# A change to a kernel

A Trainium2 kernel in raw Bass. Each change is traced through the code before it is run; then its result is given, and at the end why.

## The inputs

From the reference program:

~~~python
kernel_name = 'mk_seq_postln_d1_jaxref_r8_8ce2a7'
~~~

The reference program's inputs, by name, type and shape:

~~~text
L0_attn_x: float32 [8, 256, 256]
L0_attn_Wq1: float32 [256, 256]
L0_attn_Wq2: float32 [256, 256]
L0_attn_Wk: float32 [256, 256]
L0_attn_Wv: float32 [256, 256]
L0_attn_Wlam: float32 [256, 16]
L0_attn_Wo: float32 [256, 256]
L0_ffn_router_weight: float32 [8, 256]
L0_ffn_sh_gate: float32 [1024, 256]
L0_ffn_sh_up: float32 [1024, 256]
L0_ffn_sh_down: float32 [256, 1024]
L0_ffn_r_gate: float32 [128, 256]
L0_ffn_r_up: float32 [128, 256]
L0_ffn_r_down: float32 [256, 128]
~~~

## The kernel

This version passes the check below. Parts that the changes do not touch are left out, as marked.

~~~python
from contextlib import ExitStack
import concourse.bass as bass
from concourse import mybir
P = 128
B, T, D = 8, 256, 256
HEADS = 16
HEAD_DIM = D // HEADS
QHEADS = 2 * HEADS
INTER, MOE_INTER, ROUTED = 1024, 128, 8
TT = T // P
DK = D // P
FF_UNITS = (INTER + MOE_INTER) // P
SHARED_UNITS = INTER // P
QK_BLOCKS = 3 * D // P
Q_BLOCKS = 2 * D // P
QK_JOBS = QK_BLOCKS // 2
Q_JOBS = Q_BLOCKS // 2
BLOCK_HEADS = P // HEAD_DIM
PROJ_COLS = 4 * D + HEADS
Q_PARTS = (0, 0, 0, 1, 1, 2)
K_PARTS = (0, 1, 2, 0, 1, 0)
SLOTS = len(Q_PARTS)
STACK_LOADS = 2 * SLOTS
STACK_ROWS = SLOTS * HEAD_DIM
# ... lines 25 to 30 stand in the diff
SCALE_STEPS = 4
SCALE_GROUP, SCALE_UNIT = 3, 2
LAST_STEPS = 3
V_COLS = 32
RING = 3
STACKS = 2
X_SLOTS = 3
REST_SLOTS = 2
HALF = P // 2
Q_TILES = T // HALF
KEY_BLOCKS = D // P
# ... lines 42 to 50 stand in the diff
FF_SCORES = {0: 4, 2: 5, 4: 6}
PROJ_CHUNKS = QK_JOBS + 1
SEAM_UNITS = 2
W_PROJ = PROJ_CHUNKS
W_OUT = W_PROJ + 1
W_ROUTER = W_OUT + 1
SCALE = float(HEAD_DIM) ** -0.5
NEG = -3.0e38
EPS = 1e-5
F32 = mybir.dt.float32
F32R = mybir.dt.float32r
BF16 = mybir.dt.bfloat16
# ... lines 63 to 68 stand in the diff
            return ctx.enter_context(nc.sbuf_tensor(name, shape, dt))
        def sem(name):
            return ctx.enter_context(nc.semaphore(name))
        scratch = nc.dram_tensor("qk_parts_dram", [3, HEAD_DIM, BLOCK_HEADS, QK_JOBS, 2 * T], BF16, kind="Internal").ap()
        wp_hi, wp_lo = sb("wp_hi", [P, DK, PROJ_COLS], F32R), sb("wp_lo", [P, DK, PROJ_COLS], F32R)
        wo_hi, wo_lo = sb("wo_hi", [P, DK, D], F32R), sb("wo_lo", [P, DK, D], F32R)
        wg_hi, wg_lo = sb("wg_hi", [P, DK, 2 * FF_UNITS * P], F32R), sb("wg_lo", [P, DK, 2 * FF_UNITS * P], F32R)
        wd_hi, wd_lo = sb("wd_hi", [P, FF_UNITS, D], F32R), sb("wd_lo", [P, FF_UNITS, D], F32R)
        wr_hi, wr_lo = sb("wr_hi", [P, DK, P], F32R), sb("wr_lo", [P, DK, P], F32R)
        ident = sb("ident", [P, P])
        ident_b = sb("ident_b", [P, P], BF16)
        mask_b = sb("mask_b", [P, HALF], BF16)
# ... lines 81 to 84 left out
        q_stacks = [sb(f"q_stack{k}", [P, BLOCK_HEADS, Q_JOBS, 2 * T], BF16) for k in range(STACKS)]
        k_stacks = [sb(f"k_stack{k}", [P, BLOCK_HEADS, KEY_BLOCKS, T], BF16) for k in range(STACKS)]
# ... lines 87 to 89 left out
        neg_max = sb("neg_max", [P, HEADS, Q_TILES])
# ... lines 91 to 95 left out
        y2 = sb("y2", [P, D])
        yT_hi, yT_lo = sb("yT_hi", [P, DK, T], F32R), sb("yT_lo", [P, DK, T], F32R)
        xz = [sb(f"xz{k}", [P, TT, D]) for k in range(X_SLOTS)]
        x1T_hi, x1T_lo = sb("x1T_hi", [P, DK, T], F32R), sb("x1T_lo", [P, DK, T], F32R)
        ln_stats = sb("ln_stats", [P, 2, TT, 6])
        ln_mv = sb("ln_mv", [P, 2, TT, 2])
# ... lines 102 to 107 stand in the diff
        logitT = sb("logitT", [ROUTED, T])
        top8 = sb("top8", [P, TT, 8])
        comb = sb("comb", [P, 6, TT])
        mlp_out = sb("mlp_out", [P, 2 * TT, D])
# ... lines 112 to 114 left out
        wo_raw, wr_raw = xz[1][:, :, :], xz[2][:, :, 0:P]
        gu_cols = 2 * FF_UNITS * P
        yv_cols = GROUPS * T
        GU_PIECES = ((1, slice(0, gu_cols), prob_flat[:, DK * PROJ_COLS:DK * PROJ_COLS + gu_cols]),
                     (0, slice(0, yv_cols), yv[:, :, :].rearrange("p g t -> p (g t)")),
                     (0, slice(yv_cols, gu_cols), mlp_out[:, RING, 0:gu_cols - yv_cols]))
        DOWN_PIECES = ((slice(0, RING), mlp_out[:, 0:RING, :]), (slice(RING, 2 * RING), gate_t[:, :, :]),
# ... lines 122 to 127 stand in the diff
        ybank = [ctx.enter_context(nc.psum_tensor(f"ybank{k}", [P, 512], F32)) for k in range(2)]
# ... lines 129 to 134 stand in the diff
        wg_loaded = [sem(f"wg{n}_loaded") for n in range(len(GU_PIECES))]
        wd_loaded = [sem(f"wd{n}_loaded") for n in range(len(DOWN_PIECES))]
        parts_stored = [sem(f"parts{p}_stored") for p in range(3)]
        stack_loaded, max_loaded, out_stored = sem("stack_loaded"), sem("max_loaded"), sem("out_stored")
        consts_made, const_step = sem("consts_made"), sem("const_step")
        w_hi_done, w_lo_done = sem("w_hi_done"), sem("w_lo_done")
        mlp_w_hi_done, mlp_w_lo_done = sem("mlp_w_hi_done"), sem("mlp_w_lo_done")
# ... lines 142 to 147 stand in the diff
        y1_full, y2_full, y1_done, y2_done, y_done = (sem(n) for n in ("y1_full", "y2_full", "y1_done", "y2_done", "y_done"))
        yT_full, yT_hi_done, yT_lo_done, wo_full, z1_done = (sem(n) for n in ("yT_full", "yT_hi_done", "yT_lo_done", "wo_full", "z1_done"))
        x1_done, x1T_full, x1T_hi_done, x1T_lo_done = (sem(n) for n in ("x1_done", "x1T_full", "x1T_hi_done", "x1T_lo_done"))
        attn_step = sem("attn_step")
        norm1_scale, norm2_scale = sem("norm1_scale"), sem("norm2_scale")
        last_scale = sem("last_scale")
        gu_full, gate_th_done, gate_done, h_done, h_hi_done, h_lo_done = (sem(n) for n in ("gu_full", "gate_th_done", "gate_done", "h_done", "h_hi_done", "h_lo_done"))
        logitT_full, logitT_done, logit_full, top_done, top_exp_done = (sem(n) for n in ("logitT_full", "logitT_done", "logit_full", "top_done", "top_exp_done"))
        shared_full, routed_full, z2_shared_done, z2_done, out_done = (sem(n) for n in ("shared_full", "routed_full", "z2_shared_done", "z2_done", "out_done"))
        shared_copied, routed_copied = sem("shared_copied"), sem("routed_copied")
        last_shared_full, last_routed_full, last_shared_added, last_norm_step = (sem(n) for n in ("last_shared_full", "last_routed_full", "last_shared_added", "last_norm_step"))
        router_step, norm2_step = sem("router_step"), sem("norm2_step")
        ATTN_STEPS = 1 + 3 * TT + NORM1_STEPS
        def is_first(b):
            return b == 0
        def rest_slot(b, n):
            return rest[:, (b * QK_JOBS + n) % REST_SLOTS, :]
        def s_job(u):
# ... lines 166 to 171 stand in the diff
            return ap.rearrange("p (h i t) -> p h i t", h=2, i=Q_TILES)
        def part_order(p, n):
            view = "p (i h t) -> p h i t" if n < Q_JOBS else "p (h i t) -> p h i t"
            return parts[:, p, n, :].rearrange(view, h=2, i=Q_TILES)
        def qk_bank(b, n):
            return (ybank[0], ybank[1], misc if is_first(b) else ybank[0])[n]
        block = ctx.enter_context(nc.Block())
        @block.sync
        def _(sp):
            def load_xt(b):
                if not is_first(b):
                    sp.wait_ge(xt_hi_done, b)
                    sp.wait_ge(xt_lo_done, b)
                sp.dma_start(xt_raw[:, :, :], xT[b].rearrange("(k p) t -> p k t", p=P)).then_inc(xt_loaded, 16)
# ... lines 186 to 188 left out
            def store_parts(b, jobs):
                for n in jobs:
                    for p in range(3):
                        store_part(b, n, p)
            def load_stacks(b):
                if b >= STACKS:
                    sp.wait_ge(t_full, (b - STACKS + 1) * T_UNITS)
                for p in range(3):
                    sp.wait_ge(parts_stored[p], (b + 1) * (16 * QK_JOBS))
                    for s in range(SLOTS):
                        rows = slice(s, STACK_ROWS, SLOTS)
# ... lines 200 to 203 left out
            def load_max(b):
                for p, made in enumerate((max_h_done, max_l_done)):
                    sp.wait_ge(made, b + 1)
                    sp.dma_start(q_stacks[b % STACKS][STACK_ROWS + p:STACK_ROWS + p + 1, :, :, :], max_parts[:, p, :]).then_inc(max_loaded, 16)
            def load_x(b):
                if b >= X_SLOTS:
                    sp.wait_ge(out_stored, (b - X_SLOTS + 1) * 16)
                elif b > 0:
                    sp.wait_ge(w_lo_done, W_ROUTER)
                sp.dma_start(xz[b % X_SLOTS][:, :, :], x[b].rearrange("(t p) d -> p t d", p=P)).then_inc(x_loaded, 16)
# ... lines 214 to 219 stand in the diff
                    store_parts(i + 1, range(QK_JOBS))
                if i + 2 < B:
                    load_xt(i + 2)
                load_max(i)
                if has_next:
                    load_stacks(i + 1)
                if is_first(i):
                    for n, (units, raw) in enumerate(DOWN_PIECES):
                        sp.dma_start(raw, w_down.rearrange("(n p) d -> p n d", p=P)[:, units, :]).then_inc(wd_loaded[n], 16)
                if has_last:
                    store_out(i - 2)
            load_xt(0)
            for c in range(PROJ_CHUNKS):
                cols = proj_chunk(c)
                sp.dma_start(wp_raw[:, :, cols], w_proj[:, cols].rearrange("(k p) n -> p k n", p=P)).then_inc(wp_loaded[c], 16)
# ... lines 235 to 246 stand in the diff
            for t in range(TT):
                sp.wait_ge(out_done, (B - 1) * TT + t + 1)
                sp.dma_start(out[B - 1, t * P:(t + 1) * P, :], xz[(B - 1) % X_SLOTS][:, t, :]).then_inc(out_stored, 16)
# ... lines 250 to 269 stand in the diff
                pool.affine_select(out=half, in_=half, compare_op=ALU.is_ge, fill=NEG, base=0,
# ... lines 271 to 276 stand in the diff
            def rest_part(b, n):
                pool.wait_ge(qk_raw_done, (b - 1) * QK_JOBS + n + 1)
                pool.wait_ge(qk_h_done, b * QK_JOBS + n + 1)
                raw = psum_order(rest_slot(b, n))
                pool.tensor_tensor(raw, raw, part_order(0, n), ALU.subtract).then_inc(qk_rest_done, 1)
            def first_scale(b):
                base = b * SCALE_STEPS
# ... lines 284 to 292 left out
            def second_scale(b):
# ... lines 294 to 296 left out
                pool.tensor_scalar(ln_t[:, 1, 0, :], ln_mv[:, 1, :, 1], 1.0, EPS, ALU.mult, ALU.add).then_inc(norm2_scale, 1)
                pool.wait_ge(norm2_scale, 2 * b + 1)
                pool.tensor_tensor(ln_t[:, 1, 1, :], ln_t[:, 1, 0, :], minus_half[:, :], ALU.pow).then_inc(norm2_scale, 1)
            def third_part(b, n):
                if not is_first(b):
# ... lines 302 to 310 stand in the diff
                    pool.tensor_tensor(h_lo[:, n, :], h_full[:, n % RING, :], h_hi[:, n, :].bitcast(F32),
                                       ALU.subtract).then_inc(h_lo_done, 1)
            def causal(b, groups):
                for g in groups:
                    first = prob[:, g % RING, 0:2, 0:T].rearrange("p x (i c) -> p x i c", i=2)
                    last = prob[:, g % RING, 2, :].rearrange("p (x i c) -> p x i c", x=2, i=2)
                    for units, v in ((2, first), (3, last)):
                        pool.wait_ge(exp_done, b * T_UNITS + 3 * g + units)
                        pool.affine_select(out=v, in_=v, compare_op=ALU.is_ge, fill=0.0, base=0,
                                           pattern=[[0, 2], [HALF, 2], [0, 2], [1, HALF]], channel_multiplier=-1).then_inc(causal_done, 1)
# ... lines 321 to 329 left out
            def iteration(i, has_next, has_prev, has_last):
# ... lines 331 to 353 left out
                if has_prev:
                    h_rests(i - 1, range(FF_Y0, FF_UNITS))
                if is_first(i):
                    for n, (units, raw) in enumerate(DOWN_PIECES):
# ... lines 358 to 363 stand in the diff
            h_rests(B - 1, range(SCALE_UNIT))
            second_scale(B - 2)
            h_rests(B - 1, range(SCALE_UNIT, FF_UNITS))
            for t in range(TT):
                one = slice(t, t + 1)
# ... lines 369 to 371 left out
                pool.tensor_scalar(ln_t[:, 1, 0, one], ln_mv[:, 1, t, 1:2], 1.0, EPS, ALU.mult, ALU.add).then_inc(last_scale, 1)
                pool.wait_ge(last_scale, 2 * t + 1)
                pool.tensor_tensor(ln_t[:, 1, 1, one], ln_t[:, 1, 0, one], minus_half[:, one], ALU.pow).then_inc(last_scale, 1)
        @block.scalar
        def _(act):
            def copy(o, i):
                return nc.scalar.activation(o, i, ACT.Copy)
# ... lines 379 to 384 stand in the diff
                copy(rest_slot(b, n), qk_bank(b, n)[:, :]).then_inc(qk_raw_done, 1)
            def first_part(b, n):
                act.wait_ge(qk_full, b * QK_JOBS + n + 1)
                if not is_first(b):
                    act.wait_ge(parts_stored[0], b * (16 * QK_JOBS))
                copy(part_order(0, n), psum_order(qk_bank(b, n)[:, :])).then_inc(qk_h_done, 1)
            def second_part(b, n):
                act.wait_ge(qk_rest_done, b * QK_JOBS + n + 1)
                if not is_first(b):
                    act.wait_ge(parts_stored[1], b * (16 * QK_JOBS))
                copy(part_order(1, n), psum_order(rest_slot(b, n))).then_inc(qk_m_done, 1)
# ... lines 396 to 399 left out
            def max_first(b):
                act.wait_ge(maxT_full, b + 1)
                if not is_first(b):
                    act.wait_ge(max_loaded, b * (16 * MAX_PARTS))
                copy(max_parts[:, 0, :], misc[0:HEADS * Q_TILES, 0:P]).then_inc(max_h_done, 1)
            def exps(b, g, units=range(3)):
                for u in units:
                    act.wait_ge(t_full, b * T_UNITS + 3 * g + u + 1)
                    if u == 0 and g >= RING:
                        act.wait_ge(pv_full, b * GROUPS + g - RING + 1)
                    act.activation(prob[:, g % RING, u, :], ring[u][:, :], ACT.Exp, scale=SCALE).then_inc(exp_done, 1)
# ... lines 411 to 417 stand in the diff
            def h_first(b, n):
                act.wait_ge(h_done, b * FF_UNITS + n + 1)
                copy(h_hi[:, n, :], h_full[:, n % RING, :]).then_inc(h_hi_done, 1)
# ... lines 421 to 428 left out
            def first_norm(b):
                act.wait_ge(norm1_scale, (b + 1) * SCALE_STEPS)
                z = xz[b % X_SLOTS]
                for t in range(TT):
                    act.activation(z[:, t, :], z[:, t, :], ACT.Identity, bias=ln_shift[:, t:t + 1],
                                   scale=ln_t[:, 0, 1, t:t + 1]).then_inc(x1_done, 1)
# ... lines 435 to 456 left out
            def iteration(i, has_next, has_prev, has_last):
# ... lines 458 to 480 left out
                if has_prev:
                    router_exp(i - 1)
                    mlp_units(i - 1, (FF_FIRST,))
                max_first(i)
# ... lines 485 to 491 stand in the diff
                    gate_tanh(i - 1, FF_SCORES[0])
                for g in range(1, GROUPS):
                    exps(i, g)
                    if has_prev and g in FF_SCORES:
# ... lines 496 to 510 left out
                if has_next:
                    values(i + 1, 1)
            def split_weight(hi, raw, loaded, done=w_hi_done):
                act.wait_ge(loaded, 16)
                copy(hi, raw).then_inc(done, 1)
# ... lines 516 to 535 stand in the diff
            x1T_first(B - 1)
            router(B - 1, ybank[1])
            mlp_units(B - 1, range(1))
# ... lines 539 to 542 left out
        def _(pe):
# ... lines 544 to 547 left out
            def qk_job(b, n):
                if n == 0:
                    pe.wait_ge(xt_hi_done, b + 1)
                    pe.wait_ge(xt_lo_done, b + 1)
                if is_first(b):
                    pe.wait_ge(w_hi_done, n + 1)
                    pe.wait_ge(w_lo_done, n + 1)
                elif n == QK_JOBS - 1:
                    pe.wait_ge(qk_raw_done, (b - 1) * QK_JOBS + 1)
                    pe.wait_ge(qk_h_done, b * QK_JOBS + 1)
# ... lines 558 to 563 stand in the diff
                    pe.wait_ge(y2_done, (b - 1) * TT)
                for h in range(2):
                    f = slice((2 * n + h) * P, (2 * n + h + 1) * P)
                    for k in range(DK):
                        mm = product(qk_bank(b, n)[:, h * T:(h + 1) * T], wp_hi[:, k, f], wp_lo[:, k, f],
                                     xt_hi[:, k, :], xt_lo[:, k, :], k == 0, k == DK - 1)
                mm.then_inc(qk_full, 1)
            def v_job(b, t):
                q = slice(t * P, (t + 1) * P)
                w = slice(3 * D, PROJ_COLS)
                for k in range(DK):
                    mm = product(ring[1 + t][:, 0:D + HEADS], xt_hi[:, k, q], xt_lo[:, k, q], wp_hi[:, k, w], wp_lo[:, k, w],
                                 k == 0, k == DK - 1)
                mm.then_inc(v_full, 1)
            def keys_of(b, rows, n, tokens):
                block, row = divmod(n, BLOCK_HEADS)
                return k_stacks[b % STACKS][rows, row, block, tokens]
            def q_pair(b, rows, n, columns):
                block, row = divmod(n, BLOCK_HEADS)
                return q_stacks[b % STACKS][rows, row, block, columns]
            def s_unit(b, u):
                if u == 0:
                    if not is_first(b):
                        pe.wait_ge(exp_done, b * T_UNITS - RING + 1)
# ... lines 588 to 594 stand in the diff
                pe.matmul(o[:, :, keys - HALF:keys], ident_b[:, :], mask_b[:, :].unsqueeze(1).to_broadcast([P, len(columns), HALF]),
                          start=True, stop=False, skip_group_check=True)
                rows = slice(0, STACK_ROWS)
                for j, c in enumerate(columns):
                    row, block = spot(c)
# ... lines 600 to 607 stand in the diff
                mm.then_inc(maxT_full, 1)
# ... lines 609 to 616 stand in the diff
                        n = 2 * g + u
                        mm = pe.matmul(ring[u][:, :], keys_of(b, rows, n, slice(0, P)), q_pair(b, rows, n, slice(0, 2 * T)), start=True, stop=True)
                    else:
                        for j in range(2):
                            n = 2 * g + j
                            mm = pe.matmul(ring[u][:, j * T:(j + 1) * T], keys_of(b, rows, n, slice(P, T)), q_pair(b, rows, n, slice(T, 2 * T)),
                                           start=True, stop=True)
                    mm.then_inc(t_full, 1)
# ... lines 625 to 676 left out
            def x1T_job(b):
                pe.wait_ge(yT_lo_done, b + 1)
                for t in range(TT):
                    pe.wait_ge(x1_done, b * TT + t + 1)
                    for k in range(DK):
                        mm = pe.transpose(misc[:, k * T + t * P:k * T + (t + 1) * P], xz[b % X_SLOTS][:, t, k * P:(k + 1) * P], ident[:, :])
                mm.then_inc(x1T_full, 1)
            def gu_units(b, units, router_first=True):
                for n in units:
# ... lines 686 to 694 left out
                            pe.wait_ge(top_done, (b + 1) * TT)
                        else:
                            pe.wait_ge(z2_shared_done, b)
# ... lines 698 to 704 stand in the diff
                            mm = product(ff[n % 2][:, j * T:(j + 1) * T], wg_hi[:, k, f], wg_lo[:, k, f], x1T_hi[:, k, :], x1T_lo[:, k, :],
                                         k == 0, k == DK - 1)
                    mm.then_inc(gu_full, 1)
            def router_job(b, bank=ff[0]):
# ... lines 709 to 715 left out
                for k in range(DK):
                    mm = product(bank[:, 0:T], wr_hi[:, k, :], wr_lo[:, k, :], x1T_hi[:, k, :], x1T_lo[:, k, :], k == 0, k == DK - 1)
# ... lines 718 to 731 left out
            def shared_chunk(b, c, bank=ff[1]):
# ... lines 733 to 736 left out
                mm = down(bank, t, range(n, n + half), 0, SHARED_UNITS - 1)
                if c == DOWN_CHUNKS - 1:
                    mm.then_inc(shared_full, 1)
            def routed_job(b, bank=ff[0]):
# ... lines 741 to 743 left out
                for t in range(TT):
                    mm = down(bank, t, range(SHARED_UNITS, FF_UNITS), SHARED_UNITS, FF_UNITS - 1)
                mm.then_inc(routed_full, 1)
            def first_scores(b):
                pe.wait_ge(stack_loaded, (b + 1) * (16 * STACK_LOADS))
                for u in range(SEAM_UNITS):
# ... lines 750 to 759 stand in the diff
                        qk_job(i + 1, QK_AT.index(u))
                    if has_last and u in SHARED_AT:
                        shared_chunk(i - 2, SHARED_AT.index(u))
                    if has_prev and u == X1T_AT:
# ... lines 764 to 768 left out
                    if has_prev and u == LOGIT_AT:
                        logit_job(i - 1)
                if has_prev:
                    gu_units(i - 1, (FF_FIRST,))
# ... lines 773 to 778 stand in the diff
                        t_group(i, g)
                    if g in FF_SCORES and has_prev:
                        gu_units(i - 1, (FF_SCORES[g],))
                    if g >= 2:
                        pv_group(i, g - 2, has_next)
# ... lines 784 to 789 left out
                if has_next:
                    v_job(i + 1, 0)
                yT_job(i)
                if has_next:
                    v_job(i + 1, 1)
                    first_scores(i + 1)
# ... lines 796 to 806 stand in the diff
                shared_chunk(B - 2, c)
            routed_job(B - 2, ring[1])
            x1T_job(B - 1)
# ... lines 810 to 822 left out
        def _(dve):
# ... lines 824 to 838 left out
            def split_xt(b):
                dve.wait_ge(xt_hi_done, b + 1)
                dve.tensor_tensor(xt_lo[:, :, :], xt_raw[:, :, :], xt_hi[:, :, :].bitcast(F32), ALU.subtract).then_inc(xt_lo_done, 1)
            def qk_rest(b, n):
                dve.wait_ge(qk_h_done, b * QK_JOBS + n + 1)
                if n >= REST_SLOTS:
# ... lines 845 to 855 stand in the diff
            def mlp_unit(b, n):
                dve.wait_ge(gate_th_done, b * FF_UNITS + n + 1)
                dve.scalar_tensor_tensor(gate_t[:, n % RING, :], gate_t[:, n % RING, :], 1.0, ff[n % 2][:, 0:T], ALU.add,
                                         ALU.mult).then_inc(gate_done, 1)
                dve.wait_ge(gate_done, b * FF_UNITS + n + 1)
                if n >= RING:
                    dve.wait_ge(h_lo_done, b * FF_UNITS + n - RING + 1)
# ... lines 863 to 867 left out
            def normalize_y(b, t, step, settle):
                def heads(bank):
# ... lines 870 to 939 left out
            def last_tile(t, step, settle):
# ... lines 941 to 943 left out
                dve.tensor_tensor(z, last_shared[t][:, t * D:(t + 1) * D], z, ALU.add).then_inc(last_shared_added, 1)
# ... lines 945 to 947 left out
                step(dve.scalar_tensor_tensor(z, last_routed[t][:, t * D:(t + 1) * D], comb[:, 5, one], z, ALU.mult, ALU.add))
                settle()
                step(dve.bn_stats(ln_stats[:, 1, t, :], z))
                settle()
# ... lines 952 to 957 stand in the diff
                norm2 = stepper(norm2_step, (i - 2) * LN_STEPS)
# ... lines 959 to 969 stand in the diff
                            x1T_second(i - 1)
                        if u - 1 == LOGIT_AT:
                            router_top(i - 1, router_steps[0])
# ... lines 973 to 978 stand in the diff
                        mlp_unit(i - 1, n)
                        if n == FF_MAX[0]:
                            router_sum(i - 1, *router_steps)
                if has_prev:
# ... lines 983 to 989 stand in the diff
                    if has_last:
                        if g == 0:
                            second_norm_start(i - 2, *norm2)
                        elif g == SCALE_GROUP + 2:
# ... lines 994 to 998 left out
                if has_prev:
                    mlp_unit(i - 1, FF_Y1)
                yT_second(i)
                if i + 1 < B:
                    for u in range(SEAM_UNITS):
# ... lines 1004 to 1026 stand in the diff
            norm_mean(0, *first)
            x1T_second(B - 1)
            add_shared(B - 2)
            add_routed(B - 2, ring[1])
# ... lines 1031 to 1069 left out
~~~

## The check

Each version is built for the chip and then run in the instruction-level simulator with its race detector on. The run must end, and the outputs must be finite and agree with the reference within bounds. A version can fail by a data race, a semaphore race, a deadlock, NaN or inf, wrong values, a read of memory that it has not written, or a refusal by the build. The simulator fills memory that was never written with NaN and refuses most reads of bytes that still belong to an earlier tile.

## Change 1, to the kernel above

~~~diff
--- before.py
+++ after.py
@@ -25,6 +25,7 @@
 MAX_PARTS = 2
 GROUPS = 8
 CONSTS = 6
+PARITIES = 2
 ROUTER_STEPS = 5
 LN_STEPS = 2 * TT
 NORM1_STEPS = LN_STEPS
@@ -42,9 +43,17 @@
 S_TILE_HEADS = (8, 4, 2, 2)
 S_JOBS = tuple((i, j) for i, heads in enumerate(S_TILE_HEADS) for j in range(HEADS // heads))
 S_UNITS = len(S_JOBS)
+ROW_GROUP = 32
+FIRST_HEADS = HEADS * ROW_GROUP // P
+FIRST_TILE_HEADS = (4, 4, 2, 2)
+FIRST_JOBS = tuple((i, g * FIRST_HEADS + j * heads, heads) for i, heads in enumerate(FIRST_TILE_HEADS)
+                   for j in range(FIRST_HEADS // heads) for g in range(P // ROW_GROUP))
+FIRST_UNITS = len(FIRST_JOBS)
+FIRST_PAIRS = FIRST_UNITS // 2
 T_UNITS = 3 * GROUPS
 DOWN_CHUNKS = 4
 QK_AT = (3, 6, 10)
+FIRST_V_AT, FIRST_QK_AT = 1, (3, 5, 7)
 X1T_AT, ROUTER_AT, LOGIT_AT = 11, 15, 19
 SHARED_AT, ROUTED_AT = (1, 5, 8, 12), 18
 FF_FIRST, FF_MAX, FF_Y0, FF_Y1 = 0, range(1, 4), 7, 8
@@ -63,6 +72,7 @@
 ALU = mybir.AluOpType
 ACT = mybir.ActivationFunctionType
 AX_X = mybir.AxisListType.X
+AXES_XY = mybir.AxisListType.XY
 def build_layer(nc, x, xT, w_proj, w_out, w_gu, w_down, w_router, out):
     with ExitStack() as ctx:
         def sb(name, shape, dt=F32):
@@ -102,6 +112,7 @@
         ln_t = sb("ln_t", [P, 2, 3, TT])
         ln_shift = sb("ln_shift", [P, TT])
         minus_half = sb("minus_half", [P, TT])
+        parity = sb("parity", [P, PARITIES])
         gate_t = sb("gate_t", [P, RING, T])
         h_full = sb("h_full", [P, RING, T])
         h_hi, h_lo = sb("h_hi", [P, FF_UNITS, T], F32R), sb("h_lo", [P, FF_UNITS, T], F32R)
@@ -122,6 +133,9 @@
                        (slice(2 * RING, FF_UNITS), h_full[:, :, :]))
         W_GATE_UP = len(GU_PIECES)
         W_DOWN = W_GATE_UP + len(DOWN_PIECES)
+        spare = q_stacks[1][:, :, :, :].rearrange("p r n t -> p (r n t)").bitcast(F32)
+        q_first = spare[:, 0:Q_JOBS * 2 * T].rearrange("p (n t) -> p n t", n=Q_JOBS)
+        k_first = spare[:, Q_JOBS * 2 * T:Q_JOBS * 2 * T + PARITIES * KEY_BLOCKS * T].rearrange("p (x n t) -> p x n t", x=PARITIES, n=KEY_BLOCKS)
         def proj_chunk(c):
             return slice(c * 2 * P, (c + 1) * 2 * P if c < QK_JOBS else PROJ_COLS)
         ring = [ctx.enter_context(nc.psum_tensor(f"ring{k}", [P, 512], F32)) for k in range(RING)]
@@ -129,6 +143,7 @@
         misc = ctx.enter_context(nc.psum_tensor("misc", [P, 512], F32))
         ff = [ctx.enter_context(nc.psum_tensor(f"ff{k}", [P, 512], F32)) for k in range(2)]
         last_shared, last_routed = (ring[0], ring[1]), (ring[2], ybank[1])
+        first_banks = ((ff[0], ff[1]), (ring[0], misc))
         xt_loaded, x_loaded = sem("xt_loaded"), sem("x_loaded")
         wp_loaded = [sem(f"wp{c}_loaded") for c in range(PROJ_CHUNKS)]
         wo_loaded, wr_loaded = sem("wo_loaded"), sem("wr_loaded")
@@ -142,6 +157,7 @@
         xt_hi_done, xt_lo_done = sem("xt_hi_done"), sem("xt_lo_done")
         qk_full, qk_raw_done, qk_h_done, qk_rest_done, qk_m_done, qk_l_done = (sem(n) for n in ("qk_full", "qk_raw_done", "qk_h_done", "qk_rest_done", "qk_m_done", "qk_l_done"))
         v_full, v_copied, v_done = sem("v_full"), sem("v_copied"), sem("v_done")
+        parity_made, q_first_done, k_first_done, prob_raw_done = (sem(n) for n in ("parity_made", "q_first_done", "k_first_done", "prob_raw_done"))
         s_full, max_done = sem("s_full"), sem("max_done")
         maxT_full, max_h_done, max_l_done = sem("maxT_full"), sem("max_h_done"), sem("max_l_done")
         t_full, exp_done, causal_done, pv_full, yv_done = (sem(n) for n in ("t_full", "exp_done", "causal_done", "pv_full", "yv_done"))
@@ -166,6 +182,10 @@
             i, j = S_JOBS[u]
             heads = S_TILE_HEADS[i]
             return i, range(j * heads, (j + 1) * heads), (i + 1) * HALF
+        def units_before(b):
+            return 0 if is_first(b) else FIRST_UNITS + (b - 1) * S_UNITS
+        def first_bank(u):
+            return first_banks[u // 2 % 2][u % 2]
         def spot(column):
             return divmod(column, Q_JOBS)
         def psum_order(ap):
@@ -214,6 +234,9 @@
             def store_out(b):
                 sp.wait_ge(out_done, (b + 1) * TT)
                 sp.dma_start(out[b].rearrange("(t p) d -> p t d", p=P), xz[b % X_SLOTS][:, :, :]).then_inc(out_stored, 16)
+            def load_gate_up(n):
+                k, cols, raw = GU_PIECES[n]
+                sp.dma_start(raw, w_gu[k * P:(k + 1) * P, cols]).then_inc(wg_loaded[n], 16)
             def iteration(i, has_next=True, has_last=True):
                 load_x(i)
                 if has_next:
@@ -235,12 +258,13 @@
             sp.dma_start(wo_raw, w_out.rearrange("(k p) n -> p k n", p=P)).then_inc(wo_loaded, 16)
             sp.wait_ge(consts_made, 1)
             sp.dma_start(wr_raw[:, :, 0:ROUTED], w_router.rearrange("(k p) n -> p k n", p=P)).then_inc(wr_loaded, 16)
-            for n, (k, cols, raw) in enumerate(GU_PIECES):
-                sp.dma_start(raw, w_gu[k * P:(k + 1) * P, cols]).then_inc(wg_loaded[n], 16)
+            load_gate_up(0)
+            load_xt(1)
             for n, p in ((0, 0), (1, 0), (0, 1), (2, 0), (1, 1), (2, 1), (0, 2), (1, 2), (2, 2)):
                 store_part(0, n, p)
-            load_xt(1)
             load_stacks(0)
+            for n in range(1, len(GU_PIECES)):
+                load_gate_up(n)
             for i in range(B):
                 iteration(i, has_next=i + 1 < B, has_last=i >= 2)
             store_out(B - 2)
@@ -250,20 +274,18 @@
             sp.wait_ge(out_stored, 16 * (B - 1 + TT))
         @block.gpsimd
         def _(pool):
+            pool.memset(ident[:, :], 0.0).then_inc(const_step, 1)
+            pool.memset(ident_b[:, :], 0.0).then_inc(const_step, 1)
             pool.memset(xz[2][:, :, :], 0.0).then_inc(consts_made, 1)
             pool.wait_ge(consts_made, 1)
-            for k_stack in k_stacks:
-                pool.memset(k_stack[STACK_ROWS:STACK_ROWS + MAX_PARTS, :, :, :], 1.0).then_inc(const_step, 1)
-            pool.wait_ge(const_step, STACKS)
-            pool.memset(ident[:, :], 0.0).then_inc(const_step, 1)
-            pool.memset(ident_b[:, :], 0.0).then_inc(const_step, 1)
+            pool.wait_ge(const_step, 2)
+            for m in (ident, ident_b):
+                pool.affine_select(out=m[:, :], in_=m[:, :], compare_op=ALU.not_equal, fill=1.0, base=0,
+                                   pattern=[[-1, P]], channel_multiplier=1).then_inc(consts_made, 1)
             pool.memset(mask_b[:, :], 0.0).then_inc(const_step, 1)
             pool.memset(v_ones[:, :, :, HEAD_DIM:V_COLS], 0.0).then_inc(const_step, 1)
             pool.memset(minus_half[:, :], -0.5).then_inc(const_step, 1)
-            pool.wait_ge(const_step, STACKS + 5)
-            for m in (ident, ident_b):
-                pool.affine_select(out=m[:, :], in_=m[:, :], compare_op=ALU.not_equal, fill=1.0, base=0,
-                                   pattern=[[-1, P]], channel_multiplier=1).then_inc(consts_made, 1)
+            pool.wait_ge(const_step, 5)
             for h in range(2):
                 pool.wait_ge(consts_made, 3 + h)
                 half = mask_b[h * HALF:(h + 1) * HALF, :]
@@ -271,6 +293,10 @@
                                    pattern=[[-1, HALF]], channel_multiplier=1).then_inc(consts_made, 1)
             pool.wait_ge(consts_made, CONSTS - 1)
             pool.memset(v_ones[:, :, :, HEAD_DIM:HEAD_DIM + 1], 1.0).then_inc(consts_made, 1)
+            pool.wait_ge(consts_made, CONSTS)
+            for k_stack in k_stacks:
+                pool.memset(k_stack[STACK_ROWS:STACK_ROWS + MAX_PARTS, :, :, :], 1.0).then_inc(const_step, 1)
+            pool.wait_ge(const_step, 5 + STACKS)
             def split_xt(b):
                 pool.wait_ge(xt_hi_done, b + 1)
                 pool.tensor_tensor(xt_lo[:, :, :], xt_raw[:, :, :], xt_hi[:, :, :].bitcast(F32), ALU.subtract).then_inc(xt_lo_done, 1)
@@ -302,9 +328,9 @@
                     pool.wait_ge(parts_stored[2], b * (16 * QK_JOBS))
                 pool.wait_ge(qk_m_done, b * QK_JOBS + n + 1)
                 pool.tensor_tensor(part_order(2, n), psum_order(rest_slot(b, n)), part_order(1, n), ALU.subtract).then_inc(qk_l_done, 1)
-            def split_weight(n, lo, raw, hi):
+            def split_weight(n, lo, raw, hi, done=mlp_w_lo_done):
                 pool.wait_ge(mlp_w_hi_done, n)
-                pool.tensor_tensor(lo, raw, hi.bitcast(F32), ALU.subtract).then_inc(mlp_w_lo_done, 1)
+                pool.tensor_tensor(lo, raw, hi.bitcast(F32), ALU.subtract).then_inc(done, 1)
             def h_rests(b, units):
                 for n in units:
                     pool.wait_ge(h_hi_done, b * FF_UNITS + n + 1)
@@ -358,6 +384,8 @@
                         split_weight(W_GATE_UP + n + 1, wd_lo[:, units, :], raw, wd_hi[:, units, :])
             for n in range(QK_JOBS):
                 third_part(0, n)
+            k, cols, raw = GU_PIECES[0]
+            split_weight(1, wg_lo[:, k, cols], raw, wg_hi[:, k, cols], prob_raw_done)
             for i in range(B):
                 iteration(i, i + 1 < B, i >= 1, i >= 2)
             first_scale(B - 1)
@@ -379,6 +407,15 @@
             def split_xt(b):
                 act.wait_ge(xt_loaded, (b + 1) * 16)
                 copy(xt_hi[:, :, :], xt_raw[:, :, :]).then_inc(xt_hi_done, 1)
+            def first_query(n):
+                act.wait_ge(qk_full, n + 1)
+                copy(q_first[:, n, :].rearrange("p (i h t) -> p h i t", h=2, i=Q_TILES), psum_order(qk_bank(0, n)[:, :])).then_inc(q_first_done, 1)
+            def first_keys():
+                act.wait_ge(qk_full, QK_JOBS)
+                act.wait_ge(parity_made, PARITIES)
+                for x in range(PARITIES):
+                    act.activation(k_first[:, x, :, :], qk_bank(0, QK_JOBS - 1)[:, :].rearrange("p (n t) -> p n t", n=KEY_BLOCKS), ACT.Copy,
+                                   scale=parity[:, x:x + 1]).then_inc(k_first_done, 1)
             def raw_part(b, n):
                 act.wait_ge(qk_full, b * QK_JOBS + n + 1)
                 act.wait_ge(qk_l_done, b * QK_JOBS + n + 1 - REST_SLOTS)
@@ -411,7 +448,7 @@
             def gate_tanh(b, n):
                 act.wait_ge(gu_full, b * FF_UNITS + n + 1)
                 if is_first(b) and n == 0:
-                    act.wait_ge(mlp_w_lo_done, W_DOWN)
+                    act.wait_ge(mlp_w_lo_done, W_DOWN - 1)
                 if n >= RING:
                     act.wait_ge(h_done, b * FF_UNITS + n - RING + 1)
                 act.activation(gate_t[:, n % RING, :], ff[n % 2][:, 0:T], ACT.Tanh, scale=0.5).then_inc(gate_th_done, 1)
@@ -485,7 +522,10 @@
                 if has_prev:
                     mlp_units(i - 1, FF_MAX)
                 if is_first(i):
-                    act.wait_ge(mlp_w_lo_done, 1)
+                    for n, (k, cols, raw) in enumerate(GU_PIECES[1:]):
+                        split_weight(wg_hi[:, k, cols], raw, wg_loaded[n + 1], mlp_w_hi_done)
+                    act.wait_ge(w_lo_done, W_PROJ)
+                    act.wait_ge(prob_raw_done, 1)
                 exps(i, 0)
                 if has_prev:
                     h_first(i - 1, FF_MAX[-1])
@@ -516,20 +556,22 @@
             split_xt(0)
             for c in range(QK_JOBS):
                 split_weight(wp_hi[:, :, proj_chunk(c)], wp_raw[:, :, proj_chunk(c)], wp_loaded[c])
-                if c > 0:
-                    first_part(0, c - 1)
+            first_query(0)
+            first_part(0, 0)
             split_weight(wp_hi[:, :, proj_chunk(QK_JOBS)], wp_raw[:, :, proj_chunk(QK_JOBS)], wp_loaded[QK_JOBS])
-            second_part(0, 0)
+            first_query(1)
+            first_part(0, 1)
+            first_keys()
             first_part(0, QK_JOBS - 1)
-            for n in range(1, QK_JOBS):
+            for n in range(QK_JOBS):
                 second_part(0, n)
             act.wait_ge(consts_made, CONSTS)
             for t in range(TT):
                 values(0, t)
+            k, cols, raw = GU_PIECES[0]
+            split_weight(wg_hi[:, k, cols], raw, wg_loaded[0], mlp_w_hi_done)
             split_weight(wo_hi[:, :, :], wo_raw, wo_loaded)
             split_weight(wr_hi[:, :, :], wr_raw, wr_loaded)
-            for n, (k, cols, raw) in enumerate(GU_PIECES):
-                split_weight(wg_hi[:, k, cols], raw, wg_loaded[n], mlp_w_hi_done)
             for i in range(B):
                 iteration(i, i + 1 < B, i >= 1, i >= 2)
             first_norm(B - 1)
@@ -558,6 +600,7 @@
                 elif b == 1:
                     pe.wait_ge(qk_h_done, n + 1)
                     pe.wait_ge(qk_rest_done, n + 1)
+                    pe.wait_ge(q_first_done, n + 1)
                 elif n == 0:
                     pe.wait_ge(z1_done, b - 1)
                 else:
@@ -588,7 +631,7 @@
                 elif u < RING:
                     pe.wait_ge(v_done, b * TT + u)
                 else:
-                    pe.wait_ge(max_done, b * S_UNITS + u - RING + 1)
+                    pe.wait_ge(max_done, units_before(b) + u - RING + 1)
                 bank = ring[u % RING]
                 i, columns, keys = s_job(u)
                 o = bank[:, 0:len(columns) * keys].rearrange("p (h k) -> p h k", k=keys)
@@ -600,8 +643,34 @@
                     mm = pe.matmul(o[:, j, :], q_stacks[b % STACKS][rows, row, block, i * P:(i + 1) * P], k_stacks[b % STACKS][rows, row, block, 0:keys],
                                    start=False, stop=True, skip_group_check=True)
                 mm.then_inc(s_full, 1)
+            def first_pair(n):
+                pair = range(2 * n, 2 * n + 2)
+                if n == 0:
+                    pe.wait_ge(q_first_done, Q_JOBS)
+                    pe.wait_ge(k_first_done, PARITIES)
+                elif n == 1:
+                    pe.wait_ge(qk_h_done, QK_JOBS)
+                    pe.wait_ge(qk_rest_done, QK_JOBS)
+                else:
+                    pe.wait_ge(max_done, 2 * n - 2)
+                for u in pair:
+                    i, first, heads = FIRST_JOBS[u]
+                    keys = (i + 1) * HALF
+                    o = first_bank(u)[:, 0:heads * keys].rearrange("p (h k) -> p h k", k=keys)
+                    pe.matmul(o[:, :, keys - HALF:keys], ident_b[:, :], mask_b[:, :].unsqueeze(1).to_broadcast([P, heads, HALF]),
+                              start=True, stop=False, skip_group_check=True)
+                i, _, heads = FIRST_JOBS[2 * n]
+                keys = (i + 1) * HALF
+                for j in range(heads):
+                    for u in pair:
+                        row, block = spot(FIRST_JOBS[u][1] + j)
+                        rows = slice(row // 2 * ROW_GROUP, (row // 2 + 1) * ROW_GROUP)
+                        mm = pe.matmul(first_bank(u)[:, j * keys:(j + 1) * keys], q_first[rows, block, i * P:(i + 1) * P],
+                                       k_first[rows, row % PARITIES, block, 0:keys], start=False, stop=True, skip_group_check=True)
+                        if j == heads - 1:
+                            mm.then_inc(s_full, 1)
             def max_job(b, has_prev):
-                pe.wait_ge(max_done, b * S_UNITS + S_UNITS)
+                pe.wait_ge(max_done, units_before(b + 1))
                 if has_prev:
                     pe.wait_ge(x1T_lo_done, b)
                 mm = pe.transpose(misc[0:HEADS * Q_TILES, 0:P], neg_max[:, :, :].rearrange("p c i -> p (c i)"), ident[:, :])
@@ -609,8 +678,11 @@
             def t_group(b, g):
                 rows = slice(0, STACK_ROWS + MAX_PARTS)
                 for u in range(3):
-                    if g == 0:
-                        pe.wait_ge(max_done, b * S_UNITS + S_UNITS - RING + u + 1)
+                    if g == 0 and is_first(b):
+                        pe.wait_ge(max_done, FIRST_UNITS)
+                        pe.wait_ge(v_done, TT)
+                    elif g == 0:
+                        pe.wait_ge(max_done, units_before(b + 1) - RING + u + 1)
                     else:
                         pe.wait_ge(exp_done, b * T_UNITS + 3 * (g - 1) + u + 1)
                     if u < 2:
@@ -698,7 +770,8 @@
                     if n > 1:
                         pe.wait_ge(h_done, b * FF_UNITS + n - 1)
                     if is_first(b) and n == 0:
-                        pe.wait_ge(mlp_w_lo_done, W_GATE_UP)
+                        pe.wait_ge(prob_raw_done, 1)
+                        pe.wait_ge(mlp_w_lo_done, W_GATE_UP - 1)
                     for j in range(2):
                         f = slice((2 * n + j) * P, (2 * n + j + 1) * P)
                         for k in range(DK):
@@ -750,10 +823,18 @@
                     s_unit(b, u)
             def iteration(i, has_next, has_prev, has_last):
                 if i == 2:
-                    pe.wait_ge(mlp_w_lo_done, W_DOWN)
-                if not has_prev:
-                    first_scores(i)
-                for u in range(S_UNITS):
+                    pe.wait_ge(mlp_w_lo_done, W_DOWN - 1)
+                for n in range(0 if has_prev else FIRST_PAIRS):
+                    first_pair(n)
+                    if n == FIRST_V_AT:
+                        pe.wait_ge(w_hi_done, W_PROJ)
+                        pe.wait_ge(w_lo_done, W_PROJ)
+                        pe.wait_ge(consts_made, CONSTS)
+                        for t in range(TT):
+                            v_job(0, t)
+                    if n in FIRST_QK_AT:
+                        qk_job(1, FIRST_QK_AT.index(n))
+                for u in range(S_UNITS if has_prev else 0):
                     if u >= SEAM_UNITS:
                         s_unit(i, u)
                     if has_next and u in QK_AT:
@@ -773,6 +854,8 @@
                 max_job(i, has_prev)
                 if has_prev:
                     gu_units(i - 1, FF_MAX)
+                if not has_prev:
+                    pe.wait_ge(stack_loaded, 16 * STACK_LOADS)
                 pe.wait_ge(max_loaded, (i + 1) * (16 * MAX_PARTS))
                 for g in range(GROUPS + 2):
                     if g < GROUPS:
@@ -796,11 +879,7 @@
                 wo_job(i)
             for n in range(QK_JOBS):
                 qk_job(0, n)
-            pe.wait_ge(w_hi_done, W_PROJ)
-            pe.wait_ge(w_lo_done, W_PROJ)
-            for t in range(TT):
-                v_job(0, t)
-            pe.wait_ge(consts_made, CONSTS)
+            pe.wait_ge(consts_made, CONSTS - 1)
             for i in range(B):
                 iteration(i, i + 1 < B, i >= 1, i >= 2)
             for c in range(DOWN_CHUNKS - 1):
@@ -845,11 +924,23 @@
                     dve.wait_ge(qk_l_done, n + 1 - REST_SLOTS)
                 dve.tensor_tensor(psum_order(rest_slot(b, n)), psum_order(qk_bank(b, n)[:, :]), part_order(0, n), ALU.subtract).then_inc(qk_rest_done, 1)
             def row_max(b, u):
-                dve.wait_ge(s_full, b * S_UNITS + u + 1)
+                dve.wait_ge(s_full, units_before(b) + u + 1)
                 i, columns, keys = s_job(u)
                 dve.tensor_reduce(neg_max[:, columns.start:columns.stop, i], ring[u % RING][:, 0:len(columns) * keys].rearrange("p (h k) -> p h k", k=keys),
                                   AX_X, ALU.max,
                                   negate=True).then_inc(max_done, 1)
+            def first_max(u):
+                dve.wait_ge(s_full, u + 1)
+                i, first, heads = FIRST_JOBS[u]
+                keys = (i + 1) * HALF
+                dve.tensor_reduce(neg_max[:, first:first + heads, i], first_bank(u)[:, 0:heads * keys].rearrange("p (h k) -> p h k", k=keys),
+                                  AX_X, ALU.max,
+                                  negate=True).then_inc(max_done, 1)
+            def make_parity():
+                dve.wait_ge(consts_made, 2)
+                for x in range(PARITIES):
+                    dve.tensor_reduce(parity[:, x:x + 1], ident[:, :].rearrange("p (g x d) -> p x g d", x=PARITIES, d=HEAD_DIM)[:, x, :, :],
+                                      AXES_XY, ALU.add).then_inc(parity_made, 1)
             def max_second(b):
                 dve.wait_ge(max_h_done, b + 1)
                 dve.tensor_tensor(max_parts[:, 1, :], misc[0:HEADS * Q_TILES, 0:P], max_parts[:, 0, :], ALU.subtract).then_inc(max_l_done, 1)
@@ -952,6 +1043,12 @@
                 step(dve.bn_aggr(ln_mv[:, 1, t, :], ln_stats[:, 1, t, :]))
                 dve.wait_ge(last_scale, 2 * (t + 1))
                 dve.tensor_scalar(z, z, ln_mv[:, 1, t, 0:1], ln_t[:, 1, 1, one], ALU.subtract, ALU.mult).then_inc(out_done, 1)
+            def split_weight(n, lo, raw, hi):
+                dve.wait_ge(w_hi_done, n)
+                dve.tensor_tensor(lo, raw, hi.bitcast(F32), ALU.subtract).then_inc(w_lo_done, 1)
+            def split_mlp_weight(n, lo, raw, hi):
+                dve.wait_ge(mlp_w_hi_done, n)
+                dve.tensor_tensor(lo, raw, hi.bitcast(F32), ALU.subtract).then_inc(mlp_w_lo_done, 1)
             def iteration(i, has_prev, has_last):
                 attn = stepper(attn_step, i * ATTN_STEPS)
                 router_steps = stepper(router_step, (i - 1) * ROUTER_STEPS)
@@ -959,11 +1056,11 @@
                 if has_prev:
                     before = stepper(attn_step, i * ATTN_STEPS - NORM1_STEPS + TT)
                 if not has_prev:
-                    for u in range(SEAM_UNITS):
-                        row_max(i, u)
+                    for u in range(FIRST_UNITS):
+                        first_max(u)
                 else:
                     norm_mean(0, *before)
-                for u in range(SEAM_UNITS, S_UNITS):
+                for u in range(SEAM_UNITS, S_UNITS if has_prev else SEAM_UNITS):
                     row_max(i, u)
                     if has_prev:
                         if u - 2 == X1T_AT:
@@ -973,6 +1070,12 @@
                 if has_prev:
                     mlp_unit(i - 1, FF_FIRST)
                 max_second(i)
+                if not has_prev:
+                    split_weight(W_OUT, wo_lo[:, :, :], wo_raw, wo_hi[:, :, :])
+                    split_weight(W_ROUTER, wr_lo[:, :, :], wr_raw, wr_hi[:, :, :])
+                    for n, (k, cols, raw) in enumerate(GU_PIECES[1:]):
+                        split_mlp_weight(n + 2, wg_lo[:, k, cols], raw, wg_hi[:, k, cols])
+                    dve.wait_ge(v_done, TT)
                 attn[0](dve.tensor_scalar(lam[:, :, :], lam_th[:, :, :], 0.5, 0.5, ALU.mult, ALU.add))
                 if has_prev:
                     for n in FF_MAX:
@@ -983,7 +1086,7 @@
                     mlp_unit(i - 1, FF_SCORES[0])
                 for g in range(GROUPS):
                     if g == 0 and is_first(i):
-                        dve.wait_ge(mlp_w_lo_done, W_GATE_UP)
+                        dve.wait_ge(mlp_w_lo_done, W_GATE_UP - 1)
                     if has_prev and g + 1 in FF_SCORES:
                         mlp_unit(i - 1, FF_SCORES[g + 1])
                     evacuate_pv(i, g)
@@ -1004,23 +1107,15 @@
                         row_max(i + 1, u)
                 add_input(i)
                 norm_stats(0, xz[i % X_SLOTS], *attn)
-            def split_weight(n, lo, raw, hi):
-                dve.wait_ge(w_hi_done, n)
-                dve.tensor_tensor(lo, raw, hi.bitcast(F32), ALU.subtract).then_inc(w_lo_done, 1)
-            def split_mlp_weight(n, lo, raw, hi):
-                dve.wait_ge(mlp_w_hi_done, n)
-                dve.tensor_tensor(lo, raw, hi.bitcast(F32), ALU.subtract).then_inc(mlp_w_lo_done, 1)
             split_xt(0)
             for c in range(QK_JOBS):
                 split_weight(c + 1, wp_lo[:, :, proj_chunk(c)], wp_raw[:, :, proj_chunk(c)], wp_hi[:, :, proj_chunk(c)])
-                if c > 0:
-                    qk_rest(0, c - 1)
+                if c == 1:
+                    make_parity()
+            qk_rest(0, 0)
             split_weight(W_PROJ, wp_lo[:, :, proj_chunk(QK_JOBS)], wp_raw[:, :, proj_chunk(QK_JOBS)], wp_hi[:, :, proj_chunk(QK_JOBS)])
-            qk_rest(0, QK_JOBS - 1)
-            split_weight(W_OUT, wo_lo[:, :, :], wo_raw, wo_hi[:, :, :])
-            split_weight(W_ROUTER, wr_lo[:, :, :], wr_raw, wr_hi[:, :, :])
-            for n, (k, cols, raw) in enumerate(GU_PIECES):
-                split_mlp_weight(n + 1, wg_lo[:, k, cols], raw, wg_hi[:, k, cols])
+            for n in range(1, QK_JOBS):
+                qk_rest(0, n)
             for i in range(B):
                 iteration(i, i >= 1, i >= 2)
             first = stepper(attn_step, B * ATTN_STEPS - NORM1_STEPS + TT)
~~~

### Trace

1. The hunks in order.
   - Constants: 24 `FIRST_JOBS`, 12 pairs, `units_before`, `first_bank`.
   - `parity` tile [P, 2].
   - `q_first` and `k_first`, fp32 views over `q_stacks[1]`.
   - `first_banks` over ff0, ff1, ring0 and misc.
   - Four new semaphores.
   - SP: `load_xt(1)` before the stores, gate-up pieces 1 and 2 after `load_stacks(0)`.
   - Pool: constants reordered, the lo part of gate-up piece 0 under `prob_raw_done`.
   - ACT: `first_query`, `first_keys`, weight splits moved.
   - PE: `first_pair` replaces `s_unit` in batch 0, with `v_job(0)` and `qk_job(1)` among the pairs.
   - DVE: `make_parity`, `first_max`, weight splits moved after `max_second(0)`.

2. Sizes. `q_stacks[1]` holds 8·2·512 = 8192 bf16 per partition, which is 4096 fp32. `q_first` takes 1024 and `k_first` takes 2·2·256 = 1024, so both fit. Bank widths heads·keys are 256, 512, 384 and 512, all within one bank. `FIRST_UNITS` is 4+4+8+8 = 24.

3. Are the row groups right? `FIRST_HEADS` is 16·32/128 = 4. Unit g=0 has columns 0..3, `spot` gives rows 0 and 1, so partitions 0:32. g=1 gives rows 2 and 3, partitions 32:64, and g=3 gives 96:128. Each row group holds two heads, and `row % PARITIES` picks the copy of K with the other 16 partitions zeroed. `parity[:, x]` sums the identity over columns g·32+x·16+d, so it is 1 exactly where the partition lies in half x. `q_first` uses the `i h t` order of `part_order`, so `i*P:(i+1)*P` is query tile i, and `first_max` writes that `neg_max` column. The store of the parts is left out. With head-major projection columns the values match.

4. Accumulation and banks. The mask matmul has `start=True` on 128 output rows, so all bits of its bank are cleared. The fp32 matmuls use `start=False`: they overwrite the unmasked columns and add on the masked ones. Could two row tiles write one bank together, which the Trainium skill's PSUM page calls a collision? The two units of a pair go to `first_bank(2n)` and `first_bank(2n+1)`, different banks. Within a bank only one row group writes after the full-row mask matmul. Reuse at pair n waits `max_done` ≥ 2n-2, for n=2 units 0 and 1, and for n=11 units up to 19, which covers pair 9. Tile starts 0/32/64/96 are legal by the skill's TensorE page.

5. First use of banks. ff0 and ff1 are idle in batch 0. Pair 1 takes misc, which held K: `k_first_done` at pair 0 and `qk_h_done`, `qk_rest_done` ≥ 3 cover all its readers. ACT and DVE do not read misc at once, since `qk_rest(0,2)` waits `qk_h_done` 3, after `first_keys` on ACT. `v_job(0)` writes ring1 and ring2, which no pair uses. `t_group(0,0)` waits `max_done` 24 and `v_done` 2 before taking the ring. `max_job(0)` waits 24 before misc.

6. The alias. Can `load_stacks(1)` overwrite `q_first` while it is being read? On SP it follows `load_max(0)`, which waits `max_h_done` 1. That needs `maxT_full`, hence `max_job(0)`, hence `max_done` 24, hence all pairs complete. Ordered. `qk_job(1,0)` and `(1,1)` wait the new `q_first_done`. `qk_job(1,2)` takes the other branch, but PE has already passed `q_first_done` 2, and that branch waits `qk_raw_done` 1 and `qk_h_done` 4 for ybank0.

7. Counts. `s_full` and `max_done` reach 24 after batch 0. For b=1, `row_max` waits 24+u+1, `s_unit` waits 24+u-2, `max_job` waits 24+22. The old S_UNITS is 2+4+8+8 = 22, so every shown use has been shifted.

8. Pool constants. `const_step` goes 2, 5, 7 and `consts_made` goes 1, 3, 5, 6. `make_parity` waits 2, which is the ident select after the xz memset; each Q7 core takes its instructions in FIFO order, so ident_b cannot complete first. The ones rows of `k_stacks` now come after `consts_made` 6. Who orders them before `t_group(0)`? Pool waits `const_step` 7 before `third_part`. The stored third parts feed `load_stacks(0)`, and PE waits `stack_loaded` 192. The store's own wait on `qk_l_done` is in an unprinted line, but the chain is the one needed for its data.

9. Weight staging. Piece 0 lies in `prob`: ACT waits `w_lo_done` ≥ W_PROJ and `prob_raw_done` before `exps(0,0)`. Pieces 1 and 2 are split by ACT and then DVE before `evacuate_pv` writes yv. `mlp_w_lo_done` now totals 2+3 = 5, matching W_DOWN-1, while W_GATE_UP-1 = 2. Can Pool's down pieces meet the wait for 2 first? Pool waits `mlp_w_hi_done` ≥ 4, and its printed block is late in the iteration. ACT's down copies are not printed. DVE's two increments precede its first evacuation, and the DVE waits on itself there. PE's use is in iteration 1, after it has consumed later DVE results. No printed line lets the count mislead.

10. Were removed orders needed for wo and wr? Their lo parts now follow `max_second(0)`. The out projection needs `yT`, made by the later `yT_second` on DVE, so the lo parts precede it. `load_x(1)` waits W_ROUTER before overwriting `wo_raw`.

11. Cycles. PE pair 0 needs ACT's `first_keys`, which needs `qk_full` 3 and `parity_made` 2. Both come without PE reaching the pairs. Pair 1 needs `qk_rest(0,2)`, which waits `qk_l_done` 1: Pool `third_part(0,0)`, ACT `second_part(0,0)`, DVE `qk_rest(0,0)`, all ahead in their queues. Then `v_job(0)`, ACT `values`, the piece 0 split, Pool's split, and `split_xt(1)` feed `qk_job(1,0)` at pair 3. `load_xt(1)` has only xt hi and lo as waits. DVE's piece 1 and 2 splits wait for ACT after `max_first(0)`, which needs only max results. No cycle closes.

12. Is xt_hi overwritten before `v_job(0)` reads it? ACT runs `values(0,t)`, which consumes `v_full`, before iteration 0 and `split_xt(1)`. Pool then waits `xt_hi_done` 2 for xt_lo. Ordered, on the reading that the unprinted `values` waits `v_full`.

13. Operands. The ACT copy has a [P, 1] SBUF scale, which the ScalarE page allows. Mixed bf16 and fp32 matmuls share fp32 PSUM, and each matmul has two operands of one dtype. The max shift now differs slightly from the stacked scores, but softmax is invariant to it.

14. Weighing. No certain fault was found. The riskiest new access is the write of `q_stacks[1]` by `load_stacks(1)` over `q_first`, closed by `sp.wait_ge(made, b + 1)` in `load_max(0)`. Remaining doubt lies in builder checks on fp32 row tiles and in unprinted lines. The forecast is a pass.

Verdict before the run: it passes the check (chance of passing: 76 in 100).

### Result

The version failed with a data race.

~~~text
RaceCondition: Single-core race (core 0)
WRITE(qk_parts_dram) without proper synchronization with prior op READ(qk_parts_dram) that updates stack_loaded to 64, but this WRITE only waited on stack_loaded >= 0. Both are SDMA packets (numbered per (queue, engine) ring, over the whole run, in the order their producers registered them): prior is packets on HWDGE queue of SP (qSPDynamicHW) engines 0,1,2,3,4,5,6,7,8,9,10,11,12,13,14,15 (#21 on engine 0); current is packets on HWDGE queue of SP (qSPDynamicHW) engines 0,1,2,3,4,5,6,7 (#33 on engine 0): the two DMAs spray these bytes over their engines differently (or the simulator does not kn [cut]
Prior Instruction I-86 :  SP DMACopy out=[dt.bfloat16@q_stack0_set+16384:[[49152, 16], [1024, 8], [1, 1024]]] in=[dt.bfloat16@qk_parts_dram_set:[[1536, 128], [1, 1], [1, 1024]]] queue=qSPDynamicHW mode=Copy oob_is_err=True cce_op=AluOpType.bypass single_packet=False ant_dge_precooked=False  update:S[stack_loaded]+=16
Current Instruction I-101 :  SP DMACopy wait:S[qk_h_done]>=4 out=[dt.bfloat16@qk_parts_dram_set:[[1536, 8], [12288, 16], [1, 512]]] in=[dt.bfloat16@parts_set:[[4608, 128], [1, 1], [1, 512]]] queue=qSPDynamicHW mode=Copy oob_is_err=True cce_op=AluOpType.bypass single_packet=False ant_dge_precooked=False  update:S[parts0_stored]+=16
~~~

## Trying a fix

The prior READ, I-86, is the fourth load of `load_stacks(0)`: 4·16 = 64 on `stack_loaded`. I-101 is the first batch 1 store: it rewrites `qk_parts_dram` with a wait on `qk_h_done` >= 4 and none on `stack_loaded`. Reader and writer use engines 0-15 and 0-7, so SP's queue cannot order them; the message is cut there. Before, `first_scores(0)` held PE at `stack_loaded` 192 ahead of `qk_job(1, 0)`, and so of `qk_h_done` 4. Change 1 replaced it with `first_pair` and put PE's wait after the pairs. SP must wait for all 12 loads before its first overwrite. There, the wait also puts `load_stacks(1)`'s increments behind the 192 that PE counts, which moving PE's wait had likewise left unordered.

~~~diff
--- before.py
+++ after.py
@@ -241,4 +241,5 @@
                 load_x(i)
                 if has_next:
+                    sp.wait_ge(stack_loaded, (i + 1) * (16 * STACK_LOADS))
                     store_parts(i + 1, range(QK_JOBS))
                 if i + 2 < B:
~~~

Every stack load of batch i has landed before a store of batch i+1 rewrites the scratch. The count is exact: 192 per batch, and SP issues the next loads only after this wait. No cycle appears, since the loads need only batch i's stores, already issued. Later batches had this order through `first_scores`. What remains is a second fault behind the first, in the moved weight splits or the alias over `q_stacks[1]`; a pass is likely. Chance of passing: 83 in 100.

The patched version passed the check.

The pass confirms the lost order in the simulator; the patched version was not run on a chip. No run tested the increments of `load_stacks(1)` alone, and that moving PE's wait left them unordered rests on left-out lines: where ACT and Pool make the rest of batch 1's parts is not printed. The patch cures the fault. It holds `load_xt(2)` and `load_max(0)` behind batch 0's loads. By the printed lines a PE wait for 192 before `qk_job(1, 0)` should also do, though no run tested it; pairs 4 to 11 would then have to wait for the loads. "The loads need only batch i's stores": from batch 2 they also wait `t_full`, already passed on SP.

## Why change 1 failed

The deciding rule is in the Trainium skill's DMA page: nothing orders DMAs across the 16 engines, and the full count of a DMA's completion semaphore is what shows that it has finished. Before the change, PE's wait at the head of batch 0 supplied that order to SP by way of the first projection of batch 1. Change 1 removed that order, so a chip could load batch 1 bytes into batch 0 stacks; no run on a chip is shown.

The trace in hindsight. No step visited the reuse of `qk_parts_dram`. Step 6 tested the reuse of `q_first`, and step 8 followed the stores into `load_stacks(0)`, but neither asked when the next stores overwrite what those loads read. Step 11 came closest: it listed what feeds `qk_job(1,0)` at pair 3, a chain that ends in `split_xt(1)` and holds no wait on `stack_loaded`, and took this only as the absence of a cycle.

Step 10 asked about removed orders only for wo and wr, and no step asked what the deleted `first_scores(i)` had guarded. Its wait is printed, and `scratch` is a single tensor with no batch dimension, so the reuse could be inferred from the code, although the DMA lines of `store_part` and `load_stacks` are left out and only the message shows them. Nor did any step ask whether increments of `load_stacks(1)` could come before PE's moved wait for 192.

Step 14's "No certain fault was found" falls with the missed place, and so does its choice of the write over `q_first` as the riskiest access. The patched version leaves that alias as it was, and passes.

To carry over. When a change moves or deletes a wait on one engine, list every later access that leaned on it transitively, DRAM scratch included.
